# A change to a kernel

A Trainium2 kernel in Tile for eight cores. Each change is traced through the code before it is run; then its result is given, and at the end why.

## The inputs

From the reference program:

~~~python
kernel_name = 'mk_prb_d2_jaxref_r8_db9777'
~~~

The reference program's inputs, by name, type and shape, before any split over the cores:

~~~text
L0_attn_x: bfloat16 [8, 512, 128]
L0_attn_W1q: bfloat16 [128, 128]
L0_attn_b1q: bfloat16 [128]
L0_attn_W2q: bfloat16 [128, 128]
L0_attn_b2q: bfloat16 [128]
L0_attn_W1k: bfloat16 [128, 128]
L0_attn_b1k: bfloat16 [128]
L0_attn_W2k: bfloat16 [128, 128]
L0_attn_b2k: bfloat16 [128]
L0_attn_W1v: bfloat16 [128, 128]
L0_attn_b1v: bfloat16 [128]
L0_attn_W2v: bfloat16 [128, 128]
L0_attn_b2v: bfloat16 [128]
L0_attn_ln_w: bfloat16 [128]
L0_attn_ln_b: bfloat16 [128]
L0_ffn_w_gate: bfloat16 [352, 128]
L0_ffn_w_up: bfloat16 [352, 128]
L0_ffn_w_down: bfloat16 [128, 352]
L1_attn_Wq: bfloat16 [128, 1024]
L1_attn_bq: bfloat16 [1024]
L1_attn_Wk: bfloat16 [128, 64]
L1_attn_bk: bfloat16 [64]
L1_attn_Wv: bfloat16 [128, 64]
L1_attn_bv: bfloat16 [64]
L1_attn_Wo: bfloat16 [1024, 128]
L1_attn_bo: bfloat16 [128]
L1_ffn_Wg: bfloat16 [128, 8]
L1_ffn_bg: bfloat16 [8]
L1_ffn_W1: bfloat16 [8, 128, 512]
L1_ffn_b1: bfloat16 [8, 512]
L1_ffn_W2: bfloat16 [8, 512, 128]
L1_ffn_b2: bfloat16 [8, 128]
~~~

## The kernel

This version passes the check below. Lines that stand in the diff are not repeated here, as marked.

~~~python
from concourse import mybir
import concourse.bass as bass
dt = mybir.dt
F32 = dt.float32
BF = dt.bfloat16
# ... lines 6 to 11 stand in the diff
    every = ("core_a", "core_b", "hbm")
    return {
        "L0_attn_x": (every, None, None),
        "L0_ffn_w_gate": (every, None),
        "L0_ffn_w_up": (every, None),
        "L0_ffn_w_down": (every, None),
    }
def tok4(ap, b):
# ... lines 20 to 49 stand in the diff
    ve = pool.tile([128, n], F32, name="ve", tag=tag + "ve")
    rs = pool.tile([128, n], F32, name="rs", tag=tag + "rs")
    nm = pool.tile([128, n], F32, name="nm", tag=tag + "nm")
    for k in range(n):
        nc.vector.bn_stats(st[:, k, :], src(k))
        nc.vector.bn_aggr(mv[:, k, :], st[:, k, :])
    nc.vector.tensor_scalar(ve[:], mv[:, :, 1], eps, None, A.add)
    nc.gpsimd.tensor_tensor(rs[:], ve[:], mhalf[:, 0:n], A.pow)
    return mv, rs, nm
def neg_mean(nc, mv, rs, nm):
    nc.vector.scalar_tensor_tensor(nm[:], mv[:, :, 0], -1.0, rs[:], A.mult, A.mult)
def kernel(tc, ins, outs):
    nc = tc.nc
# ... lines 63 to 71 stand in the diff
        nc.sync.dma_start(out=x_sb[:], in_=ins["L0_attn_x"][0].rearrange("(b p) c -> p b c", p=128))
        wraw = wp.tile([88, 192], BF, name="wraw")
        nc.scalar.dma_start(out=wraw[0:44, 0:128], in_=ins["L0_ffn_w_gate"][:, :])
        nc.scalar.dma_start(out=wraw[44:88, 0:128], in_=ins["L0_ffn_w_up"][:, :])
        nc.scalar.dma_start(out=wraw[:, 128:192], in_=ins["L0_ffn_w_down"][:, :].flatten().rearrange("(p e) -> p e", e=64))
        w0 = {}
        for nm in ["W1q", "W1k", "W1v", "W2q", "W2k", "W2v"]:
            w0[nm] = wp.tile([128, 128], BF, name=nm)
        for nm in ["W1q", "W1k", "W1v"]:
            nc.sync.dma_start(out=w0[nm][:], in_=ins["L0_attn_" + nm][:, :])
        rows = wp.tile([16, 128], BF, name="rows")
        for i, nm in enumerate(["b1q", "b1k", "b1v", "b2q", "b2k"]):
            nc.sync.dma_start(out=rows[i:i + 1, :], in_=ins["L0_attn_" + nm][:].unsqueeze(0))
        for nm in ["W2q", "W2k", "W2v"]:
            nc.sync.dma_start(out=w0[nm][:], in_=ins["L0_attn_" + nm][:, :])
        nc.sync.dma_start(out=rows[5:13, :], in_=ins["L1_attn_bq"][:].rearrange("(j f) -> j f", f=128))
        nc.sync.dma_start(out=rows[13:14, 0:64], in_=ins["L1_attn_bk"][:].unsqueeze(0))
        nc.sync.dma_start(out=rows[13:14, 64:128], in_=ins["L1_attn_bk"][:].unsqueeze(0))
        NR = 14
        b2v_r = wp.tile([1, 128], BF, name="b2v_r")
        nc.sync.dma_start(out=b2v_r[:], in_=ins["L0_attn_b2v"][:].unsqueeze(0))
        lnw = wp.tile([128, 128], BF, name="lnw")
        nc.sync.dma_start(out=lnw[:], in_=ins["L0_attn_ln_w"][:].unsqueeze(0).to_broadcast([128, 128]))
        lnb = wp.tile([1, 128], BF, name="lnb")
        nc.sync.dma_start(out=lnb[:], in_=ins["L0_attn_ln_b"][:].unsqueeze(0))
        wk2 = wp.tile([128, 128], BF, name="wk2")
        nc.sync.dma_start(out=wk2[:, 0:64], in_=ins["L1_attn_Wk"][:, :])
        nc.sync.dma_start(out=wk2[:, 64:128], in_=ins["L1_attn_Wk"][:, :])
        wq = wp.tile([128, 1024], BF, name="wq")
        nc.sync.dma_start(out=wq[:], in_=ins["L1_attn_Wq"][:, :])
        wv = wp.tile([128, 64], BF, name="wv")
        nc.sync.dma_start(out=wv[:], in_=ins["L1_attn_Wv"][:, :])
        bv_r = wp.tile([1, 64], BF, name="bv_r")
        nc.sync.dma_start(out=bv_r[:], in_=ins["L1_attn_bv"][:].unsqueeze(0))
        wgt = wp.tile([128, 8], BF, name="wgt")
        nc.sync.dma_start(out=wgt[:], in_=ins["L1_ffn_Wg"][:, :])
        bg_r = wp.tile([1, 8], BF, name="bg_r")
        nc.sync.dma_start(out=bg_r[:], in_=ins["L1_ffn_bg"][:].unsqueeze(0))
        b2o = wp.tile([8, 128], BF, name="b2o")
        nc.sync.dma_start(out=b2o[:], in_=ins["L1_ffn_b2"][:, :])
        bo_r = wp.tile([1, 128], BF, name="bo_r")
        nc.sync.dma_start(out=bo_r[:], in_=ins["L1_attn_bo"][:].unsqueeze(0))
        b1r = wp.tile([8, 512], BF, name="b1r")
        nc.sync.dma_start(out=b1r[:], in_=ins["L1_ffn_b1"][:, :])
        mhalf = wp.tile([128, 4], F32, name="mhalf")
        V.memset(mhalf[:], -0.5)
        ones1 = wp.tile([1, 128], BF, name="ones1")
        V.memset(ones1[:], 1.0)
        onesc = wp.tile([128, 1], BF, name="onesc")
        V.memset(onesc[:], 1.0)
        cmean = wp.tile([128, 128], BF, name="cmean")
        V.memset(cmean[:], -0.125 / 256.0)
# ... lines 124 to 129 stand in the diff
        G.memset(ident[:], 0.0)
        G.affine_select(out=ident[:], in_=ident[:], compare_op=A.not_equal, fill=1.0, base=0, pattern=[[-1, 128]], channel_multiplier=1)
        identf = wp.tile([128, 128], F32, name="identf")
# ... lines 133 to 159 stand in the diff
            s1, s2 = cc.sems
            i1 = cc.remote_dma_broadcast_einops(gu_all[:], gu_my[:], remote_sem=s1, repeat="R p f -> S p R f")
# ... lines 162 to 169 stand in the diff
        for t in (wo[0:1, 0, 0:1], w1[0:1, 0, 0:1], w2[0:1, 0, 0, 0:1]):
            G.tensor_copy(t, gu_all[0:1, 0, 0:1])
# ... lines 172 to 192 stand in the diff
            ps = bank("qk0_ps")
            T.matmul(ps[:], lhsT=w0["W2" + n][:], rhs=hT[n][:], start=True, stop=True)
            qk0[n] = sb.tile([128, 512], BF, name="qk0" + n)
            S.activation(qk0[n][:], ps[:], AF.Identity, bias=cols[:, 3 + i:4 + i])
        qT0, kT0 = qk0["q"], qk0["k"]
        vps = bank("v0_ps")
        for b in range(4):
            T.matmul(vps[:, b * 128:(b + 1) * 128], lhsT=hT["v"][:, b * 128:(b + 1) * 128], rhs=w0["W2v"][:], start=True, stop=False)
# ... lines 201 to 216 stand in the diff
            n = 512 - 128 * jb
            T.matmul(ps[:, 0:n], lhsT=kT0[:, jb * 128:(jb + 1) * 128], rhs=qT0[:, jb * 128:512], start=True, stop=True)
# ... lines 219 to 298 stand in the diff
        rsum = sb.tile([128, 16, 4], F32, name="rsum")
        att = sb.tile([128, 4, 128], F32, name="att")
        pts = {}
        def qproj(j):
# ... lines 303 to 448 stand in the diff
                    hp = slice(hh * 64, hh * 64 + 64)
                    for ib in range(4):
                        c = slice(ib * 128, (ib + 1) * 128)
                        ps = two("s2_ps")
                        T.matmul(ps[:, 0, :], lhsT=qT[hp, j, c], rhs=kT[hp, :], start=True, stop=True)
                        mx = wk.tile([128, 1], F32, name="mx")
                        V.tensor_reduce(mx[:], ps[:, 0, :], X, A.max)
                        V.tensor_scalar(mx[:], mx[:], -0.125, None, A.mult)
                        p2 = wk.tile([128, 512], BF, name="p2")
                        S.activation(p2[:], ps[:, 0, :], AF.Exp, bias=mx[:], scale=0.125)
                        tp = bank("p2T_ps", BF)
                        for t in range(4):
# ... lines 461 to 487 stand in the diff
            cc.remote_dma_broadcast_einops(every[:], res[:].rearrange("p a b -> p (a b)"), remote_sem=recv, repeat="R p f -> S p R f")
            cc.wait_inc(recv, 16, acquire=[every[:]])
        nc.sync.dma_start(out=out[:, :, :].rearrange("r (p b) c -> p r b c", b=4), in_=every[:].rearrange("p r (b c) -> p r b c", c=128))
~~~

## The check

Each version is built for the chip and then run in the instruction-level simulator with its race detector on. The run must end, and the outputs must be finite and agree with the reference within bounds. A version can fail by a data race, a semaphore race, a deadlock, NaN or inf, wrong values, a read of memory that it has not written, or a refusal by the build. The simulator fills memory that was never written with NaN and refuses most reads of bytes that still belong to an earlier tile. Tile gives a tile its slot at its first write; tiles of one tag take their slots in the order in which the code first writes them, while other ready work may be reordered; a deadlock over slots is found when the kernel is built.

## Change 1, to the kernel above

~~~diff
--- before.py
+++ after.py
@@ -6,6 +6,7 @@
 A = mybir.AluOpType
 AF = mybir.ActivationFunctionType
 X = mybir.AxisListType.X
+ET = mybir.EngineType
 FR = dt.float32r
 SIXTH = (1.0 + 2.0**-17) / 6.0
 def input_shard_spec():
@@ -20,30 +21,45 @@
     return ap.rearrange("p (a b) -> p a b", b=4)[:, :, b]
 def bc(ap, n):
     return ap.unsqueeze(len(ap.shape)).to_broadcast(list(ap.shape) + [n])
-def fp4_scale(nc, pool, src, nb, tag, parts=128):
+def fp4_steps(nc, pool, src, nb, tag, scaled, parts=128):
+    n = nb * 16
+    p = slice(0, parts)
+    V = nc.vector
     amax = pool.tile([128, nb], F32, name="q_amax", tag=tag + "a")
     sc = pool.tile([128, nb], F32, name="q_sc", tag=tag + "s")
     inv = pool.tile([128, nb], F32, name="q_inv", tag=tag + "i")
-    p = slice(0, parts)
-    nc.vector.tensor_reduce(amax[p, :], src.rearrange("p (a b) -> p a b", b=16), X, A.max, apply_absolute_value=True)
-    nc.vector.tensor_scalar(sc[p, :], amax[p, :], SIXTH, 1e-12, A.mult, A.max)
-    nc.vector.reciprocal(inv[p, :], sc[p, :])
-    return sc, inv
-def fp4_round(nc, pool, src, inv, nb, tag, parts=128):
-    n = nb * 16
-    p = slice(0, parts)
-    blk = lambda t: t.rearrange("p (a b) -> p a b", b=16)
-    V = nc.vector
     xn = pool.tile([128, n], F32, name="q_xn", tag=tag + "x")
+    ex = pool.tile([128, n], dt.int32, name="q_ex", tag=tag + "b")
     c = pool.tile([128, n], BF, name="q_c", tag=tag + "c")
     t = pool.tile([128, n], BF, name="q_t", tag=tag + "t")
+    V.tensor_reduce(amax[p, :], blk(src), X, A.max, apply_absolute_value=True)
+    yield
+    V.tensor_scalar(sc[p, :], amax[p, :], SIXTH, 1e-12, A.mult, A.max)
+    yield
+    V.reciprocal(inv[p, :], sc[p, :])
+    yield
     V.tensor_tensor(blk(xn[p, :]), blk(src), bc(inv[p, :], 16), A.mult)
-    ex = pool.tile([128, n], dt.int32, name="q_ex", tag=tag + "b")
+    yield
     V.tensor_scalar(ex[p, :], xn[p, :].bitcast(dt.int32), 0x7F800000, None, A.bitwise_and)
+    yield
     V.tensor_scalar(c[p, :], ex[p, :].bitcast(F32), 1.0, 96.0, A.max, A.mult)
+    yield
     V.tensor_tensor(t[p, :], xn[p, :], c[p, :], A.add)
+    yield
     V.tensor_tensor(t[p, :], t[p, :], c[p, :], A.subtract)
-    return t
+    yield
+    for eng, dst, c0, w in scaled:
+        eng.tensor_tensor(blk(dst), blk(t[p, c0:c0 + w]), bc(sc[p, c0 // 16:(c0 + w) // 16], 16), A.mult)
+        yield
+def blk(ap):
+    return ap.rearrange("p (a b) -> p a b", b=16)
+def run(*gens, n=None):
+    gens = list(gens)
+    while gens and n != 0:
+        for g in list(gens):
+            if next(g, gens) is gens:
+                gens.remove(g)
+        n = None if n is None else n - 1
 def ln_stats(nc, pool, src, eps, mhalf, tag, n=1):
     st = pool.tile([128, n, 6], F32, name="st", tag=tag + "st")
     mv = pool.tile([128, n, 2], F32, name="mv", tag=tag + "mv")
@@ -63,9 +79,10 @@
     V, S, G, T = nc.vector, nc.scalar, nc.gpsimd, nc.tensor
     out = outs[0]
     with tc.sbuf_pool(name="w", bufs=1) as wp, tc.sbuf_pool(name="sb", bufs=1) as sb, \
-            tc.sbuf_pool(name="wk", bufs=2) as wk, tc.psum_pool(name="ps", bufs=1) as pp:
+            tc.sbuf_pool(name="wk", bufs=2) as wk, tc.psum_pool(name="ps", bufs=1) as pp, \
+            tc.manual_schedule(engines={ET.PE, ET.Activation, ET.DVE, ET.Pool}):
         def bank(name, dtype=F32):
-            return pp.tile([128, 512 if dtype == F32 else 1024], dtype, name=name, tag="b", bufs=4)
+            return pp.tile([128, 512 if dtype == F32 else 1024], dtype, name=name, tag="b", bufs=3)
         def two(name):
             return pp.tile([128, 2, 512], F32, name=name, tag="S", bufs=2)
         x_sb = wp.tile([128, 4, 128], BF, name="x_sb")
@@ -124,6 +141,11 @@
         v_aug = sb.tile([128, 4, 65], BF, name="v_aug")
         V.memset(v_aug[:], 1.0)
         g9 = sb.tile([128, 4, 8], BF, name="g9")
+        hq = [sb.tile([128, 384], BF, name="hq%d" % b) for b in range(4)]
+        for b in range(4):
+            V.memset(hq[b][:, 352:384], 0.0)
+        wdq = sb.tile([128, 384], BF, name="wdq")
+        V.memset(wdq[:, 352:384], 0.0)
         dummy = wp.tile([1, 4], F32, name="dummy")
         S.activation(dummy[:, 0:1], mhalf[0:1, 0:1], AF.Gelu)
         ident = wp.tile([128, 128], BF, name="ident")
@@ -133,27 +155,32 @@
         G.tensor_copy(identf[:], ident[:])
         identr = wp.tile([128, 128], FR, name="identr")
         G.tensor_copy(identr[:], ident[:])
+        lower = wp.tile([128, 8, 8], BF, name="lower")
+        G.memset(lower[:], 1.0)
+        G.affine_select(out=lower[:], in_=lower[:], compare_op=A.is_gt, fill=0.0, base=0, pattern=[[1, 8], [-1, 8]], channel_multiplier=0)
         maskT = wp.tile([128, 128], BF, name="maskT")
         G.memset(maskT[:], 1.0)
         G.affine_select(out=maskT[:], in_=maskT[:], compare_op=A.is_ge, fill=0.0, base=0, pattern=[[1, 128]], channel_multiplier=-1)
-        blk = lambda t: t.rearrange("p (a b) -> p a b", b=16)
         xn = sb.tile([128, 4, 128], F32, name="xn")
         xnb = sb.tile([128, 4, 128], BF, name="xnb")
         mv, rs, nm = ln_stats(nc, sb, lambda b: x_sb[:, b, :], 1e-5, mhalf, "l0", 4)
+        wgu = sb.tile([88, 128], F32, name="wgu")
+        wdn = sb.tile([88, 64], BF, name="wdn")
+        wq4 = fp4_steps(nc, sb, wraw[:], 12, "qw", [(V, wgu[:], 0, 128), (V, wdn[:], 128, 64)], parts=88)
+        run(wq4, n=6)
         neg_mean(nc, mv, rs, nm)
         for b in range(4):
             S.activation(xnb[:, b, :], x_sb[:, b, :], AF.Identity, bias=nm[:, b:b + 1], scale=rs[:, b:b + 1])
             V.tensor_scalar(xn[:, b, :], x_sb[:, b, :], mv[:, b, 0:1], rs[:, b:b + 1], A.subtract, A.mult)
-        wsc, winv = fp4_scale(nc, sb, wraw[:], 12, "qw", parts=88)
-        wt = fp4_round(nc, sb, wraw[:], winv, 12, "qw", parts=88)
-        wgu = sb.tile([88, 128], F32, name="wgu")
-        V.tensor_tensor(blk(wgu[:]), blk(wt[0:88, 0:128]), bc(wsc[0:88, 0:8], 16), A.mult)
-        wdn = sb.tile([88, 64], BF, name="wdn")
-        V.tensor_tensor(blk(wdn[:]), blk(wt[0:88, 128:192]), bc(wsc[0:88, 8:12], 16), A.mult)
+            run(wq4, n=1)
+        rps = bank("rps", BF)
+        T.transpose(rps[:, 0:NR], rows[0:NR, :], ident[0:NR, 0:NR])
+        cols = wp.tile([128, NR], F32, name="cols")
         ps = bank("wgu_ps")
         T.transpose(ps[:, 0:88], wgu[:], identf[0:88, 0:88])
         gu_my = sb.tile([128, 88], FR, name="gu_my")
         S.copy(gu_my[:], ps[:, 0:88])
+        S.copy(cols[:], rps[:, 0:NR])
         gu_all = sb.tile([128, 8, 88], FR, name="gu_all")
         wd_all = nc.dram_tensor("wd_all", [8, 88, 64], BF, kind="Internal")
         with tc.collective(replica_groups=[list(range(8))], shared_outs=[gu_all[:], wd_all[:, :, :]], sems=2) as cc:
@@ -162,8 +189,7 @@
             i2 = cc.remote_dma_broadcast_einops(wd_all[:, :, :], wdn[:], remote_sem=s2, repeat="R p f -> S R p f")
             cc.wait_inc(s1, i1, acquire=[gu_all[:]])
             cc.wait_inc(s2, i2, acquire=[wd_all[:, :, :]])
-        wdq = sb.tile([128, 352], BF, name="wdq")
-        nc.sync.dma_start(out=wdq[:], in_=wd_all[:, :, :].rearrange("r p f -> (r p f)").rearrange("(a n) -> a n", n=352))
+        nc.sync.dma_start(out=wdq[:, 0:352], in_=wd_all[:, :, :].rearrange("r p f -> (r p f)").rearrange("(a n) -> a n", n=352))
         wo = wp.tile([128, 8, 128], BF, name="wo")
         w1 = wp.tile([128, 8, 512], BF, name="w1")
         w2 = wp.tile([128, 8, 4, 128], BF, name="w2")
@@ -172,21 +198,21 @@
         nc.sync.dma_start(out=wo[:], in_=ins["L1_attn_Wo"][:, :].rearrange("(j p) f -> p j f", p=128))
         nc.sync.dma_start(out=w1[:], in_=ins["L1_ffn_W1"][:, :, :].rearrange("e f h -> f e h"))
         nc.sync.dma_start(out=w2[:], in_=ins["L1_ffn_W2"][:, :, :].rearrange("e (p c) f -> p e c f", c=4))
-        rps = bank("rps", BF)
-        T.transpose(rps[:, 0:NR], rows[0:NR, :], ident[0:NR, 0:NR])
-        cols = wp.tile([128, NR], F32, name="cols")
-        S.copy(cols[:], rps[:, 0:NR])
+        xq = sb.tile([128, 4, 128], F32, name="xq")
+        half = lambda t, g: t[:, 2 * g:2 * g + 2, :].rearrange("p a b -> p (a b)")
+        run(*[fp4_steps(nc, sb, half(xn, g), 16, "qx%d" % g, [(V, half(xq, g), 0, 256)]) for g in range(2)])
         ps = bank("xnT_ps", BF)
         for b in range(4):
             T.transpose(ps[:, b * 128:(b + 1) * 128], xnb[:, b, :], ident[:])
         xnT = sb.tile([128, 512], BF, name="xnT")
         S.copy(xnT[:], ps[:, 0:512])
-        hT = {}
+        hT, hps = {}, {}
         for i, n in enumerate("qkv"):
-            ps = bank("h_ps")
-            T.matmul(ps[:], lhsT=w0["W1" + n][:], rhs=xnT[:], start=True, stop=True)
+            hps[n] = bank("h_ps")
+            T.matmul(hps[n][:], lhsT=w0["W1" + n][:], rhs=xnT[:], start=True, stop=True)
+        for i, n in enumerate("qkv"):
             hT[n] = sb.tile([128, 512], BF, name="h" + n)
-            S.activation(hT[n][:], ps[:], AF.Gelu, bias=cols[:, i:i + 1])
+            S.activation(hT[n][:], hps[n][:], AF.Gelu, bias=cols[:, i:i + 1])
         S.activation(dummy[:, 1:2], hT["v"][0:1, 0:1], AF.Silu)
         qk0 = {}
         for i, n in enumerate("qk"):
@@ -201,16 +227,19 @@
             T.matmul(vps[:, b * 128:(b + 1) * 128], lhsT=ones1[:], rhs=b2v_r[:], start=False, stop=True)
         v0 = sb.tile([128, 4, 128], BF, name="v0")
         S.copy(v0[:].rearrange("p a b -> p (a b)"), vps[:])
-        xq = sb.tile([128, 4, 128], F32, name="xq")
-        xf = xn[:].rearrange("p a b -> p (a b)")
-        xsc, xinv = fp4_scale(nc, sb, xf, 32, "qx")
-        xt = fp4_round(nc, sb, xf, xinv, 32, "qx")
-        V.tensor_tensor(blk(xq[:].rearrange("p a b -> p (a b)")), blk(xt[:]), bc(xsc[:], 16), A.mult)
+        xqT = sb.tile([128, 512], FR, name="xqT")
         ps = bank("xqT_ps")
         for b in range(4):
             T.transpose(ps[:, b * 128:(b + 1) * 128], xq[:, b, :], identf[:])
-        xqT = sb.tile([128, 512], FR, name="xqT")
         S.copy(xqT[:], ps[:])
+        gus, sgs = {}, {}
+        def gate_up(b):
+            gus[b] = two("gu")
+            T.matmul(gus[b][:, 0, 0:352], lhsT=xqT[:, b * 128:(b + 1) * 128], rhs=gu_all[:, :, 0:44], start=True, stop=True)
+            T.matmul(gus[b][:, 1, 0:352], lhsT=xqT[:, b * 128:(b + 1) * 128], rhs=gu_all[:, :, 44:88], start=True, stop=True)
+        def silu(b):
+            sgs[b] = wk.tile([128, 352], F32, name="sg")
+            S.activation(sgs[b][:], gus[b][:, 0, 0:352], AF.Silu)
         sT = sb.tile([128, 4, 512], BF, name="sT")
         for jb in range(4):
             ps = bank("s0_ps")
@@ -219,80 +248,100 @@
             V.tensor_tensor(sT[:, jb, jb * 128:(jb + 1) * 128], ps[:, 0:128], maskT[:], A.mult)
             if n > 128:
                 S.copy(sT[:, jb, (jb + 1) * 128:512], ps[:, 128:n])
-        o0 = bank("o0_ps")
+        gate_up(0)
+        gate_up(1)
+        silu(0)
+        silu(1)
+        o0 = pp.tile([128, 512], F32, name="o0_ps", tag="fin", bufs=1)
         on = sb.tile([128, 4, 128], F32, name="on")
         for ib in range(4):
             for jb in range(ib + 1):
                 T.matmul(o0[:, ib * 128:(ib + 1) * 128], lhsT=sT[:, jb, ib * 128:(ib + 1) * 128], rhs=v0[:, jb, :], start=(jb == 0), stop=(jb == ib))
         mv, rs, nm = ln_stats(nc, sb, lambda b: o0[:, b * 128:(b + 1) * 128], 1e-5 * 128 * 256, mhalf, "l0o", 4)
-        neg_mean(nc, mv, rs, nm)
-        for ib in range(4):
-            S.activation(on[:, ib, :], o0[:, ib * 128:(ib + 1) * 128], AF.Identity, bias=nm[:, ib:ib + 1], scale=rs[:, ib:ib + 1])
-        G.tensor_tensor(on[:], on[:], lnw[:].unsqueeze(1).to_broadcast([128, 4, 128]), A.mult)
-        hq = {}
-        for b in range(4):
-            gu = two("gu")
-            T.matmul(gu[:, 0, 0:352], lhsT=xqT[:, b * 128:(b + 1) * 128], rhs=gu_all[:, :, 0:44], start=True, stop=True)
-            T.matmul(gu[:, 1, 0:352], lhsT=xqT[:, b * 128:(b + 1) * 128], rhs=gu_all[:, :, 44:88], start=True, stop=True)
-            sg = wk.tile([128, 352], F32, name="sg")
-            S.activation(sg[:], gu[:, 0, 0:352], AF.Silu)
-            h = wk.tile([128, 352], F32, name="h")
-            V.tensor_tensor(h[:], sg[:], gu[:, 1, 0:352], A.mult)
-            hsc, hinv = fp4_scale(nc, wk, h[:], 22, "qh")
-            ht = fp4_round(nc, wk, h[:], hinv, 22, "qh")
-            hq[b] = wk.tile([128, 352], BF, name="hq", bufs=4)
-            G.tensor_tensor(blk(hq[b][:]), blk(ht[:]), bc(hsc[:], 16), A.mult)
         ps = bank("wdT_ps", BF)
         wdT = sb.tile([128, 3, 128], BF, name="wdT")
-        for a, n in ((0, 128), (1, 128), (2, 96)):
-            T.transpose(ps[0:n, a * 128:(a + 1) * 128], wdq[:, a * 128:a * 128 + n], ident[:])
-        S.copy(wdT[:, 0:2, :].rearrange("p a b -> p (a b)"), ps[:, 0:256])
-        S.copy(wdT[0:96, 2, :], ps[0:96, 256:384])
-        S.activation(dummy[:, 2:3], sg[0:1, 0:1], AF.Exp)
-        hqT = sb.tile([128, 3, 512], BF, name="hqT")
+        for a in range(3):
+            T.transpose(ps[:, a * 128:(a + 1) * 128], wdq[:, a * 128:(a + 1) * 128], ident[:])
+        wdT_ps = ps
         x1 = sb.tile([128, 4, 128], F32, name="x1")
         xn2 = sb.tile([128, 4, 128], BF, name="xn2")
         xT = sb.tile([128, 512], BF, name="xT")
         kT = sb.tile([128, 512], BF, name="kT")
         qT = sb.tile([128, 8, 512], BF, name="qT")
         nb = sb.tile([128, 1], F32, name="nb")
-        for b in range(4):
-            c = slice(b * 128, (b + 1) * 128)
+        hqT = [sb.tile([128, 3, 128], BF, name="hqT%d" % b) for b in range(4)]
+        def hquant(b, last):
+            h = wk.tile([128, 352], F32, name="h")
+            V.tensor_tensor(h[:], sgs[b][:], gus[b][:, 1, 0:352], A.mult)
+            yield
+            yield from fp4_steps(nc, wk, h[:], 22, "qh", [(last, hq[b][:, 0:352], 0, 352)])
+        dps = {}
+        def down0(b):
             ps = bank("hT_ps", BF)
-            for a, n in ((0, 128), (1, 128), (2, 96)):
-                T.transpose(ps[0:n, a * 128:(a + 1) * 128], hq[b][:, a * 128:a * 128 + n], ident[:])
-            S.copy(hqT[:, 0:2, c], ps[:, 0:256].rearrange("p (a b) -> p a b", b=128))
-            S.copy(hqT[0:96, 2, c], ps[0:96, 256:384])
-            dps = bank("d_ps")
-            T.matmul(dps[:, 0:128], lhsT=ident[:], rhs=x_sb[:, b, :], start=True, stop=False)
-            T.matmul(dps[:, 0:128], lhsT=ones1[:], rhs=lnb[:], start=False, stop=False)
-            for a, n in ((0, 128), (1, 128), (2, 96)):
-                T.matmul(dps[:, 0:128], lhsT=hqT[0:n, a, c], rhs=wdT[0:n, a, :], start=False, stop=(a == 2))
-            V.tensor_tensor(x1[:, b, :], dps[:, 0:128], on[:, b, :], A.add)
-            mv, rs, nm = ln_stats(nc, wk, lambda k: x1[:, b, :], 1e-5, mhalf, "l1")
-            V.tensor_scalar(xn2[:, b, :], x1[:, b, :], mv[:, 0, 0:1], rs[:], A.subtract, A.mult)
+            for a in range(3):
+                T.transpose(ps[:, a * 128:(a + 1) * 128], hq[b][:, a * 128:(a + 1) * 128], ident[:])
+            S.copy(hqT[b][:].rearrange("p a b -> p (a b)"), ps[:, 0:384])
+            dps[b] = bank("d_ps")
+            T.matmul(dps[b][:, 0:128], lhsT=ident[:], rhs=x_sb[:, b, :], start=True, stop=False)
+            T.matmul(dps[b][:, 0:128], lhsT=ones1[:], rhs=lnb[:], start=False, stop=False)
+            for a in range(3):
+                T.matmul(dps[b][:, 0:128], lhsT=hqT[b][:, a, :], rhs=wdT[:, a, :], start=False, stop=(a == 2))
+        lns = {}
+        def norm1(g):
+            for b in (2 * g, 2 * g + 1):
+                V.tensor_tensor(x1[:, b, :], dps[b][:, 0:128], on[:, b, :], A.add)
+            lns[g] = ln_stats(nc, wk, lambda k: x1[:, 2 * g + k, :], 1e-5, mhalf, "l1", 2)
+        def front(g):
+            mv, rs, nm = lns[g]
             ps = bank("xT_ps", BF)
-            T.transpose(ps[:, 0:128], xn2[:, b, :], ident[:])
-            S.copy(xT[:, c], ps[:, 0:128])
-            if b % 2:
-                c = slice((b - 1) * 128, (b + 1) * 128)
-                ps = bank("k_ps")
-                T.matmul(ps[:, 0:256], lhsT=wk2[:], rhs=xT[:, c], start=True, stop=True)
-                T.matmul(ps[:, 256:512], lhsT=wq[:, 0:128], rhs=xT[:, c], start=True, stop=True)
-                V.tensor_scalar(kT[:, c], ps[:, 0:256], cols[:, 13:14], None, A.add)
-                S.activation(qT[:, 0, c], ps[:, 256:512], AF.Identity, bias=cols[:, 5:6])
-            if b == 1:
-                smp = two("smp")
-                T.matmul(smp[:, 0, 0:256], lhsT=qT[0:64, 0, 0:128], rhs=kT[0:64, 0:256], start=True, stop=True)
-                T.matmul(smp[:, 1, 0:256], lhsT=qT[64:128, 0, 0:128], rhs=kT[64:128, 0:256], start=True, stop=True)
-                rm = sb.tile([128, 2], F32, name="rm")
-                V.tensor_reduce(rm[:], smp[:, :, 0:256], X, A.max)
-                rmb = sb.tile([128, 2], BF, name="rmb")
-                V.tensor_copy(rmb[:], rm[:])
-                nbp = bank("nb_ps")
-                T.matmul(nbp[:, 0:1], lhsT=cmean[:], rhs=rmb[:, 0:1], start=True, stop=False)
-                T.matmul(nbp[:, 0:1], lhsT=cmean[:], rhs=rmb[:, 1:2], start=False, stop=True)
-                V.tensor_scalar(nb[:], nbp[:, 0:1], 20.0, None, A.subtract)
+            for k in range(2):
+                b = 2 * g + k
+                V.tensor_scalar(xn2[:, b, :], x1[:, b, :], mv[:, k, 0:1], rs[:, k:k + 1], A.subtract, A.mult)
+                T.transpose(ps[:, k * 128:(k + 1) * 128], xn2[:, b, :], ident[:])
+            c = slice(g * 256, (g + 1) * 256)
+            S.copy(xT[:, c], ps[:, 0:256])
+            kps = bank("k_ps")
+            qps = bank("q0_ps")
+            T.matmul(kps[:, 0:256], lhsT=wk2[:], rhs=xT[:, c], start=True, stop=True)
+            T.matmul(qps[:, 0:256], lhsT=wq[:, 0:128], rhs=xT[:, c], start=True, stop=True)
+            V.tensor_scalar(kT[:, c], kps[:, 0:256], cols[:, 13:14], None, A.add)
+            S.activation(qT[:, 0, c], qps[:, 0:256], AF.Identity, bias=cols[:, 5:6])
+        q0, q1 = hquant(0, G), hquant(1, G)
+        run(q0, q1, n=4)
+        neg_mean(nc, mv, rs, nm)
+        for ib in range(4):
+            S.activation(on[:, ib, :], o0[:, ib * 128:(ib + 1) * 128], AF.Identity, bias=nm[:, ib:ib + 1], scale=rs[:, ib:ib + 1])
+        S.copy(wdT[:].rearrange("p a b -> p (a b)"), wdT_ps[:, 0:384])
+        G.tensor_tensor(on[:], on[:], lnw[:].unsqueeze(1).to_broadcast([128, 4, 128]), A.mult)
+        gate_up(2)
+        gate_up(3)
+        silu(2)
+        silu(3)
+        S.activation(dummy[:, 2:3], sgs[3][0:1, 0:1], AF.Exp)
+        run(q0, q1)
+        down0(0)
+        down0(1)
+        q2, q3 = hquant(2, G), hquant(3, V)
+        run(q2, q3, n=5)
+        norm1(0)
+        run(q2, q3, n=2)
+        front(0)
+        run(q2, q3)
+        down0(2)
+        down0(3)
+        smp = two("smp")
+        T.matmul(smp[:, 0, 0:256], lhsT=qT[0:64, 0, 0:128], rhs=kT[0:64, 0:256], start=True, stop=True)
+        T.matmul(smp[:, 1, 0:256], lhsT=qT[64:128, 0, 0:128], rhs=kT[64:128, 0:256], start=True, stop=True)
+        rm = sb.tile([128, 2], F32, name="rm")
+        V.tensor_reduce(rm[:], smp[:, :, 0:256], X, A.max)
+        rmb = sb.tile([128, 2], BF, name="rmb")
+        V.tensor_copy(rmb[:], rm[:])
+        norm1(1)
+        nbp = bank("nb_ps")
+        T.matmul(nbp[:, 0:1], lhsT=cmean[:], rhs=rmb[:, 0:1], start=True, stop=False)
+        T.matmul(nbp[:, 0:1], lhsT=cmean[:], rhs=rmb[:, 1:2], start=False, stop=True)
+        V.tensor_scalar(nb[:], nbp[:, 0:1], 20.0, None, A.subtract)
+        front(1)
         ao = sb.tile([128, 4, 1024], BF, name="ao")
         aoT = sb.tile([128, 8, 512], BF, name="aoT")
         sums = sb.tile([128, 16, 4], F32, name="sums")
@@ -303,146 +352,177 @@
             ps = bank("q_ps")
             T.matmul(ps[:], lhsT=wq[:, j * 128:(j + 1) * 128], rhs=xT[:], start=True, stop=True)
             V.tensor_scalar(qT[:, j, :], ps[:], cols[:, 5 + j:6 + j], None, A.add)
-        def scores(j):
-            pts[j] = []
-            for t in range(4):
-                ps = two("s_ps")
-                for hh in range(2):
-                    T.matmul(ps[:, hh, :], lhsT=kT[hh * 64:hh * 64 + 64, t * 128:(t + 1) * 128], rhs=qT[hh * 64:hh * 64 + 64, j, :], start=True, stop=True)
-                pt = wk.tile([128, 2, 512], BF, name="pt", tag="pt", bufs=10)
-                S.activation(pt[:], ps[:], AF.Exp, bias=nb[:], scale=0.125)
-                pts[j].append(pt)
-        def av(j):
+        def scores(j, t):
+            ps = two("s_ps")
             for hh in range(2):
-                ops = bank("o_ps")
-                ov = ops[:, 0:260].rearrange("p (a b) -> p a b", b=65)
-                for ib in range(4):
-                    for t in range(4):
-                        T.matmul(ov[:, ib, :], lhsT=pts[j][t][:, hh, ib * 128:(ib + 1) * 128], rhs=v_aug[:, t, :], start=(t == 0), stop=(t == 3))
-                hd = 2 * j + hh
-                V.tensor_copy(sums[:, hd, :], ov[:, :, 64])
-                V.reciprocal(rsum[:, hd, :], sums[:, hd, :])
-                V.tensor_tensor(ao[:, :, hd * 64:(hd + 1) * 64], ov[:, :, 0:64], bc(rsum[:, hd, :], 64), A.mult)
-        def rest(fin):
-            T.matmul(fin[:], lhsT=ones1[:], rhs=bo_r[:].unsqueeze(1).to_broadcast([1, 4, 128]), start=True, stop=False)
-            for b in range(4):
-                T.matmul(fin[:, b * 128:(b + 1) * 128], lhsT=tok4(x1T[:], b), rhs=identr[:], start=False, stop=False)
-                T.matmul(fin[:, b * 128:(b + 1) * 128], lhsT=gT[:, b * 128:(b + 1) * 128], rhs=b2o[:], start=False, stop=False)
-        def wo_mm(j, fin):
+                T.matmul(ps[:, hh, :], lhsT=kT[hh * 64:hh * 64 + 64, t * 128:(t + 1) * 128], rhs=qT[hh * 64:hh * 64 + 64, j, :], start=True, stop=True)
+            pt = wk.tile([128, 2, 512], BF, name="pt", tag="pt", bufs=10)
+            S.activation(pt[:], ps[:], AF.Exp, bias=nb[:], scale=0.125)
+            pts[j, t] = pt
+        def av(j, hh):
+            ops = bank("o_ps")
+            ov = ops[:, 0:260].rearrange("p (a b) -> p a b", b=65)
+            for ib in range(4):
+                for t in range(4):
+                    T.matmul(ov[:, ib, :], lhsT=pts[j, t][:, hh, ib * 128:(ib + 1) * 128], rhs=v_aug[:, t, :], start=(t == 0), stop=(t == 3))
+            hd = 2 * j + hh
+            V.tensor_copy(sums[:, hd, :], ov[:, :, 64])
+            V.reciprocal(rsum[:, hd, :], sums[:, hd, :])
+            V.tensor_tensor(ao[:, :, hd * 64:(hd + 1) * 64], ov[:, :, 0:64], bc(rsum[:, hd, :], 64), A.mult)
+        def ao_t(j):
             tp = bank("aoT_ps", BF)
             for b in range(4):
                 T.transpose(tp[:, b * 128:(b + 1) * 128], ao[:, b, j * 128:(j + 1) * 128], ident[:])
             V.tensor_copy(aoT[:, j, :], tp[:, 0:512])
+        def wo_mm(j, fin):
             for b in range(4):
                 T.matmul(fin[:, b * 128:(b + 1) * 128], lhsT=tok4(aoT[:, j, :], b), rhs=wo[:, j, :], start=False, stop=(j == 7 and b == 3))
-        scores(0)
-        vp = bank("v_ps")
-        for b in range(4):
-            T.matmul(vp[:, b * 64:(b + 1) * 64], lhsT=xT[:, b * 128:(b + 1) * 128], rhs=wv[:], start=True, stop=False)
-            T.matmul(vp[:, b * 64:(b + 1) * 64], lhsT=ones1[:], rhs=bv_r[:], start=False, stop=True)
-        V.tensor_copy(v_aug[:, :, 0:64], vp[:, 0:256].rearrange("p (a b) -> p a b", b=64))
-        qproj(1)
-        scores(1)
-        qproj(2)
-        lg = bank("lg_ps")
-        for b in range(4):
-            T.matmul(lg[:, b * 8:(b + 1) * 8], lhsT=tok4(xT[:], b), rhs=wgt[:], start=True, stop=False)
-            T.matmul(lg[:, b * 8:(b + 1) * 8], lhsT=ones1[:], rhs=bg_r[:], start=False, stop=True)
-        lgv = lg[:, 0:32].rearrange("p (a b) -> p a b", b=8)
-        gm = sb.tile([128, 4], F32, name="gm")
-        V.tensor_reduce(gm[:], lgv, X, A.max)
-        gz = sb.tile([128, 4, 8], F32, name="gz")
-        V.tensor_tensor(gz[:], lgv, bc(gm[:], 8), A.subtract)
-        ge = sb.tile([128, 4, 8], F32, name="ge")
-        S.activation(ge[:], gz[:], AF.Exp)
-        gs = sb.tile([128, 4], F32, name="gs")
-        V.tensor_reduce(gs[:], ge[:], X, A.add)
-        V.reciprocal(gs[:], gs[:])
-        gp = sb.tile([128, 4, 8], F32, name="gp")
-        V.tensor_tensor(gp[:], ge[:], bc(gs[:], 8), A.mult)
-        rank = sb.tile([128, 4, 8], F32, name="rank")
-        V.memset(rank[:], 0.0)
-        cmp = sb.tile([128, 4, 8], F32, name="cmp")
-        for e in range(8):
-            if e > 0:
-                V.tensor_tensor(cmp[:, :, 0:e], gp[:, :, e:e + 1].to_broadcast([128, 4, e]), gp[:, :, 0:e], A.is_gt)
-            V.tensor_tensor(cmp[:, :, e:8], gp[:, :, e:e + 1].to_broadcast([128, 4, 8 - e]), gp[:, :, e:8], A.is_ge)
-            V.memset(cmp[:, :, e:e + 1], 0.0)
-            V.tensor_tensor(rank[:], rank[:], cmp[:], A.add)
-        gsel = sb.tile([128, 4, 8], F32, name="gsel")
-        V.scalar_tensor_tensor(gsel[:], rank[:], 1.5, gp[:], A.is_lt, A.mult)
-        gs2 = sb.tile([128, 4], F32, name="gs2")
-        V.tensor_reduce(gs2[:], gsel[:], X, A.add)
-        V.tensor_scalar(gs2[:], gs2[:], 1e-8, None, A.add)
-        V.reciprocal(gs2[:], gs2[:])
+        def fin_x1(fin):
+            T.matmul(fin, lhsT=ones1[:], rhs=bo_r[:].unsqueeze(1).to_broadcast([1, 4, 128]), start=True, stop=False)
+            for b in range(4):
+                T.matmul(fin[:, b * 128:(b + 1) * 128], lhsT=tok4(x1T[:], b), rhs=identr[:], start=False, stop=False)
+        def fin_b2(fin):
+            for b in range(4):
+                T.matmul(fin[:, b * 128:(b + 1) * 128], lhsT=gT[:, b * 128:(b + 1) * 128], rhs=b2o[:], start=False, stop=False)
+        def vproj():
+            vp = bank("v_ps")
+            for b in range(4):
+                T.matmul(vp[:, b * 64:(b + 1) * 64], lhsT=xT[:, b * 128:(b + 1) * 128], rhs=wv[:], start=True, stop=False)
+                T.matmul(vp[:, b * 64:(b + 1) * 64], lhsT=ones1[:], rhs=bv_r[:], start=False, stop=True)
+            V.tensor_copy(v_aug[:, :, 0:64], vp[:, 0:256].rearrange("p (a b) -> p a b", b=64))
         gate = sb.tile([128, 4, 8], F32, name="gate")
-        V.tensor_tensor(gate[:], gsel[:], bc(gs2[:], 8), A.mult)
-        V.tensor_copy(g9[:], gate[:])
-        av(0)
-        qproj(3)
-        scores(2)
+        def gating():
+            lg = bank("lg_ps")
+            for b in range(4):
+                T.matmul(lg[:, b * 8:(b + 1) * 8], lhsT=tok4(xT[:], b), rhs=wgt[:], start=True, stop=False)
+                T.matmul(lg[:, b * 8:(b + 1) * 8], lhsT=ones1[:], rhs=bg_r[:], start=False, stop=True)
+            lgv = lg[:, 0:32].rearrange("p (a b) -> p a b", b=8)
+            gm = sb.tile([128, 4], F32, name="gm")
+            V.tensor_reduce(gm[:], lgv, X, A.max)
+            yield
+            gz = sb.tile([128, 4, 8], F32, name="gz")
+            V.tensor_tensor(gz[:], lgv, bc(gm[:], 8), A.subtract)
+            yield
+            ge = sb.tile([128, 4, 8], F32, name="ge")
+            S.activation(ge[:], gz[:], AF.Exp)
+            yield
+            gs = sb.tile([128, 4], F32, name="gs")
+            V.tensor_reduce(gs[:], ge[:], X, A.add)
+            yield
+            V.reciprocal(gs[:], gs[:])
+            yield
+            gp = sb.tile([128, 4, 8], F32, name="gp")
+            V.tensor_tensor(gp[:], ge[:], bc(gs[:], 8), A.mult)
+            yield
+            other = gp[:].unsqueeze(2).to_broadcast([128, 4, 8, 8])
+            mine = gp[:].unsqueeze(3).to_broadcast([128, 4, 8, 8])
+            gt = sb.tile([128, 4, 8, 8], BF, name="gt")
+            V.tensor_tensor(gt[:], other, mine, A.is_gt)
+            yield
+            eq = sb.tile([128, 4, 8, 8], BF, name="eq")
+            V.tensor_tensor(eq[:], other, mine, A.is_equal)
+            yield
+            V.tensor_tensor(eq[:], eq[:], lower[:].unsqueeze(1).to_broadcast([128, 4, 8, 8]), A.mult)
+            yield
+            V.tensor_tensor(gt[:], gt[:], eq[:], A.add)
+            yield
+            rank = sb.tile([128, 4, 8], F32, name="rank")
+            V.tensor_reduce(rank[:], gt[:], X, A.add)
+            yield
+            gsel = sb.tile([128, 4, 8], F32, name="gsel")
+            V.scalar_tensor_tensor(gsel[:], rank[:], 1.5, gp[:], A.is_lt, A.mult)
+            yield
+            gs2 = sb.tile([128, 4], F32, name="gs2")
+            V.tensor_reduce(gs2[:], gsel[:], X, A.add)
+            yield
+            V.tensor_scalar(gs2[:], gs2[:], 1e-8, None, A.add)
+            yield
+            V.reciprocal(gs2[:], gs2[:])
+            yield
+            V.tensor_tensor(gate[:], gsel[:], bc(gs2[:], 8), A.mult)
+            yield
+            V.tensor_copy(g9[:], gate[:])
+            yield
+            tp = bank("gT_ps", BF)
+            for b in range(4):
+                T.transpose(tp[0:8, b * 128:(b + 1) * 128], g9[:, b, :], ident[:])
+            V.tensor_copy(gT[:], tp[0:8, 0:512])
+            yield
         gT = sb.tile([8, 512], BF, name="gT")
-        tp = bank("gT_ps", BF)
-        for b in range(4):
-            T.transpose(tp[0:8, b * 128:(b + 1) * 128], g9[:, b, :], ident[:])
-        V.tensor_copy(gT[:], tp[0:8, 0:512])
-        ps = bank("x1T_ps")
-        for b in range(4):
-            T.transpose(ps[:, b * 128:(b + 1) * 128], x1[:, b, :], identf[:])
         x1T = sb.tile([128, 512], FR, name="x1T")
-        V.tensor_copy(x1T[:], ps[:])
-        ps = bank("b1T_ps", BF)
         b1T = wp.tile([128, 4, 8], F32, name="b1T")
-        for cc in range(4):
-            T.transpose(ps[:, cc * 8:cc * 8 + 8], b1r[:, :].rearrange("e (p c) -> e p c", c=4)[:, :, cc], ident[0:8, 0:8])
-        V.tensor_copy(b1T[:].rearrange("p a b -> p (a b)"), ps[:, 0:32])
-        fin = bank("fin_ps")
-        rest(fin)
-        wo_mm(0, fin)
-        for j in range(1, 8):
-            if j < 5:
-                qproj(j + 3)
-            if j < 6:
-                scores(j + 2)
-            av(j)
-            wo_mm(j, fin)
-        V.tensor_copy(att[:], fin[:].rearrange("p (a b) -> p a b", b=128))
-        smm = sb.tile([128, 2], F32, name="smm")
-        sflat = sums[:].rearrange("p a b -> p (a b)")
-        V.tensor_reduce(smm[:, 0:1], sflat, X, A.min)
-        V.tensor_reduce(smm[:, 1:2], sflat, X, A.max)
-        okl = sb.tile([128, 1], F32, name="okl")
-        V.tensor_scalar(okl[:], smm[:, 0:1], 1e-30, None, A.is_ge)
-        okb = sb.tile([128, 1], BF, name="okb")
-        V.scalar_tensor_tensor(okb[:], smm[:, 1:2], 1e30, okl[:], A.is_le, A.mult)
-        ps = bank("flag_ps")
-        T.matmul(ps[0:1, 0:1], lhsT=okb[:], rhs=onesc[:], start=True, stop=True)
-        flag = sb.tile([1, 1], dt.int32, name="flag")
-        V.tensor_copy(flag[:], ps[0:1, 0:1])
+        def x1_t():
+            ps = bank("x1T_ps")
+            for b in range(4):
+                T.transpose(ps[:, b * 128:(b + 1) * 128], x1[:, b, :], identf[:])
+            V.tensor_copy(x1T[:], ps[:])
+        def b1_t():
+            ps = bank("b1T_ps", BF)
+            for cc in range(4):
+                T.transpose(ps[:, cc * 8:cc * 8 + 8], b1r[:, :].rearrange("e (p c) -> e p c", c=4)[:, :, cc], ident[0:8, 0:8])
+            V.tensor_copy(b1T[:].rearrange("p a b -> p (a b)"), ps[:, 0:32])
+        gating_steps = gating()
+        fin = None
+        for s in range(32):
+            j, t = divmod(s, 4)
+            scores(j, t)
+            if s == 0:
+                qproj(1)
+                vproj()
+            elif s == 1:
+                qproj(2)
+            elif s == 2:
+                x1_t()
+            elif s == 3:
+                b1_t()
+            if j > 0:
+                if t == 0:
+                    if j == 2:
+                        fin = pp.tile([128, 512], F32, name="fin", tag="fin", bufs=1)
+                        fin_x1(fin[:])
+                    if j > 1:
+                        wo_mm(j - 2, fin)
+                    av(j - 1, 0)
+                elif t == 1:
+                    av(j - 1, 1)
+                elif t == 2:
+                    if j < 6:
+                        qproj(j + 2)
+                else:
+                    ao_t(j - 1)
+            if s > 1:
+                run(gating_steps, n=1)
+            if s == 25:
+                run(gating_steps)
+                fin_b2(fin)
         acc = sb.tile([128, 4, 128], F32, name="acc")
         res = sb.tile([128, 4, 128], BF, name="res")
-        hts = {}
-        def up(e):
-            hts[e] = wk.tile([128, 4, 512], BF, name="ht", tag="ht", bufs=3)
-            for cc in range(4):
-                if cc % 2 == 0:
-                    ups = two("up_ps")
-                T.matmul(ups[:, cc % 2, :], lhsT=w1[:, e, :].rearrange("f (p c) -> f p c", c=4)[:, :, cc], rhs=xT[:], start=True, stop=True)
-                S.activation(hts[e][:, cc, :], ups[:, cc % 2, :], AF.Gelu_apprx_tanh, bias=b1T[:, cc, e:e + 1])
-        def down(e):
-            yps = bank("y_ps")
-            dst = res if e == 7 else acc
-            for b in range(4):
-                for cc in range(4):
-                    T.matmul(yps[:, b * 128:(b + 1) * 128], lhsT=tok4(hts[e][:, cc, :], b), rhs=w2[:, e, cc, :], start=(cc == 0), stop=(cc == 3))
+        hts, yps = {}, {}
+        def up(u):
+            ups = two("up_ps")
+            e, h = divmod(u, 2)
+            hts[u] = wk.tile([128, 2, 512], BF, name="ht", tag="ht", bufs=4)
+            for k in range(2):
+                T.matmul(ups[:, k, :], lhsT=w1[:, e, :].rearrange("f (p c) -> f p c", c=4)[:, :, 2 * h + k], rhs=xT[:], start=True, stop=True)
+            for k in range(2):
+                S.activation(hts[u][:, k, :], ups[:, k, :], AF.Gelu_apprx_tanh, bias=b1T[:, 2 * h + k, e:e + 1])
+        def down(u):
+            e, h = divmod(u, 2)
+            if h == 0:
+                yps[e] = bank("y_ps") if e < 7 else pp.tile([128, 512], F32, name="y7_ps", tag="fin", bufs=1)
+            for k in range(2):
+                for b in range(4):
+                    T.matmul(yps[e][:, b * 128:(b + 1) * 128], lhsT=tok4(hts[u][:, k, :], b), rhs=w2[:, e, 2 * h + k, :], start=(h == 0 and k == 0 and b == 0), stop=(h == 1 and k == 1 and b == 3))
+        def add_expert(e, dst):
             for b in range(4):
                 if e == 0:
-                    V.tensor_scalar(acc[:, b, :], yps[:, b * 128:(b + 1) * 128], gate[:, b, e:e + 1], None, A.mult)
+                    V.tensor_scalar(dst[:, b, :], yps[e][:, b * 128:(b + 1) * 128], gate[:, b, e:e + 1], None, A.mult)
                 else:
-                    V.scalar_tensor_tensor(dst[:, b, :], yps[:, b * 128:(b + 1) * 128], gate[:, b, e:e + 1], acc[:, b, :], A.mult, A.add)
+                    V.scalar_tensor_tensor(dst[:, b, :], yps[e][:, b * 128:(b + 1) * 128], gate[:, b, e:e + 1], acc[:, b, :], A.mult, A.add)
         def true_max_attention():
-            fin2 = pp.tile([128, 512], F32, name="fin2", tag="b", bufs=4)
-            rest(fin2)
+            fin2 = two("fin2")[:, 0, :]
+            fin_x1(fin2)
+            fin_b2(fin2)
             for j in range(8):
                 for hh in range(2):
                     hd = 2 * j + hh
@@ -461,27 +541,52 @@
                             T.transpose(tp[:, t * 128:(t + 1) * 128], p2[:, t * 128:(t + 1) * 128], ident[:])
                         p2T = wk.tile([128, 512], BF, name="p2T")
                         V.tensor_copy(p2T[:], tp[:, 0:512])
-                        o2 = bank("o2_ps")
+                        o2 = ps[:, 1, :]
                         for t in range(4):
                             T.matmul(o2[:, 0:65], lhsT=p2T[:, t * 128:(t + 1) * 128], rhs=v_aug[:, t, :], start=(t == 0), stop=(t == 3))
                         rz = wk.tile([128, 1], F32, name="rz")
                         V.reciprocal(rz[:], o2[:, 64:65])
                         V.tensor_scalar(ao[:, ib, hd * 64:(hd + 1) * 64], o2[:, 0:64], rz[:], None, A.mult)
+                ao_t(j)
                 wo_mm(j, fin2)
-            V.tensor_copy(att[:], fin2[:].rearrange("p (a b) -> p a b", b=128))
+            V.tensor_copy(att[:], fin2.rearrange("p (a b) -> p a b", b=128))
         up(0)
-        for e in range(7):
-            if e < 6:
-                up(e + 1)
-            down(e)
-            if e == 5:
-                ok = nc.values_load(flag[0:1, 0:1], min_val=0, max_val=128)
-                with tc.If(ok < 128):
-                    true_max_attention()
-                V.tensor_tensor(acc[:], acc[:], att[:], A.add)
-            if e == 6:
-                up(7)
-        down(7)
+        wo_mm(6, fin)
+        av(7, 0)
+        up(1)
+        av(7, 1)
+        smm = sb.tile([128, 2], F32, name="smm")
+        sflat = sums[:].rearrange("p a b -> p (a b)")
+        V.tensor_reduce(smm[:, 0:1], sflat, X, A.min)
+        V.tensor_reduce(smm[:, 1:2], sflat, X, A.max)
+        okl = sb.tile([128, 1], F32, name="okl")
+        V.tensor_scalar(okl[:], smm[:, 0:1], 1e-30, None, A.is_ge)
+        okb = sb.tile([128, 1], BF, name="okb")
+        V.scalar_tensor_tensor(okb[:], smm[:, 1:2], 1e30, okl[:], A.is_le, A.mult)
+        down(0)
+        up(2)
+        ao_t(7)
+        down(1)
+        add_expert(0, acc)
+        flp = bank("flag_ps")
+        T.matmul(flp[0:1, 0:1], lhsT=okb[:], rhs=onesc[:], start=True, stop=True)
+        flag = sb.tile([1, 1], dt.int32, name="flag")
+        V.tensor_copy(flag[:], flp[0:1, 0:1])
+        up(3)
+        wo_mm(7, fin)
+        V.tensor_copy(att[:], fin[:].rearrange("p (a b) -> p a b", b=128))
+        for u in range(4, 16):
+            up(u)
+            down(u - 2)
+            if u % 2:
+                add_expert(u // 2 - 1, acc)
+        down(14)
+        down(15)
+        ok = nc.values_load(flag[0:1, 0:1], min_val=0, max_val=128)
+        with tc.If(ok < 128):
+            true_max_attention()
+        V.tensor_tensor(acc[:], acc[:], att[:], A.add)
+        add_expert(7, res)
         every = sb.tile([128, 8, 512], BF, name="every")
         with tc.collective(replica_groups=[list(range(8))], shared_outs=[every[:]], sems=1) as cc:
             (recv,) = cc.sems
~~~

### Trace

1. Hunks in diff order.
- `ET` is a new name for the engine types.
- `fp4_scale` and `fp4_round` become the generator `fp4_steps` (tags `tag`+a,s,i,x,b,c,t); `blk` and `run` become module functions.
- `tc.manual_schedule` fixes the order of PE, Activation, DVE and Pool. Tag "b" drops from 4 slots to 3.
- New `hq0..3`, padded `wdq` [128,384] and `lower`. The weight quantisation interleaves with `xn`; `cols` moves up.
- `xq` is made in two halves; three `h_ps` are live together; `gate_up` and `silu` are split out.
- `o0` moves to tag "fin". `hquant`, `down0`, `norm1` and `front` replace the per-block loop.
- A 32-step loop holds scores, av, projections and `gating`. Experts go in half units `up(u)`/`down(u)`, with `y7_ps` in "fin".
- The fallback branch reuses tag "S", and the flag test moves to the end.

2. PSUM space. Tag "b" has 3 slots of 2 KiB, "S" has 2 slots of 4 KiB, and "fin" has 1 slot of 2 KiB. That is 3 + 4 + 1 = 8 banks, exactly the 16 KiB per partition the Trainium skill gives. It fits.

3. Does `run` count steps correctly? `run(wq4, n=6)` issues amax, sc, inv, xn, ex, c. The block loop calls `run(wq4, n=1)` four times: t add, t subtract, `wgu`, `wdn`. Both products are therefore issued before `T.transpose(ps[:, 0:88], wgu[:], ...)`. Slices agree: 128 columns with `sc[p, 0:8]`, then 64 with `sc[p, 8:12]`. For the halves of `xn`, n = 256 and nb = 16; for h, n = 352 and nb = 22. The sequence of operations is the old one, so the rounding is unchanged.

4. Early "b" slots in fixed order. `rps` and `wgu_ps` take two, and `S.copy(gu_my...)` and `S.copy(cols...)` free them. `xnT_ps` is freed by `S.copy(xnT...)`, which the first h matmul needs anyway. Three `h_ps` fill all three slots. The next `qk0_ps` waits for the Gelu of q, which stands earlier on Activation and needs only `hps` and `cols`. No cycle.

5. The tag "S" tiles. `gate_up(0)` and `gate_up(1)` take both slots. `gate_up(2)` needs slot 0 back, whose last readers are `silu(0)` and the first step of `hquant(0)`. Both are issued before it, since `run(q0, q1, n=4)` does h, amax, sc, inv. `sg` has bufs=2, and `sgs[2]` waits on the same h product. Closed the same way.

6. Tag "b" around `down0`. `wdT_ps` is written before `gate_up(2)` and freed by `S.copy(wdT...)` ahead of `down0(0)`. Call the slots A, B, C: hT0=A, d0=B, hT1=C, d1=A once `hqT[0]` is copied. `d0` and `d1` wait for `norm1(0)`, preceded on DVE by the first five steps of q2 and q3, which need only `sgs` and `gus`. `xT_ps` takes C; `k_ps` and `q0_ps` take freed ones. `down0(2)` and `down0(3)` repeat this; then `nb_ps` and `front(1)` follow `norm1(1)`. No instruction waits on a later one.

7. DVE against Pool. `neg_mean` waits for the pow on Pool, which stands before the `on` product there. That product waits for Activation, which waits for `neg_mean`, already issued on DVE. hq0 and hq1 follow on Pool. `norm1(0)`'s pow stands before hq2, and `front(0)`'s `xn2` waits for it. For the "qh" tags the second pair waits on reads by the completed first pair. The chain always points backward.

8. Are the padded columns written? `V.memset(hq[b][:, 352:384], 0.0)` and the one for `wdq` precede the full 128-column transposes; 0:352 come from the `scaled` product and the DMA. 8·88·64 = 45056 = 128·352, so `wdq` is full. The pad adds 0·0.

9. Is the new rank equal to the old? `lower` keeps 1 where i − j > 0. `gt[i, j]` is gp[j] > gp[i], and `eq` counts ties for j < i. The old loop counted strictly greater, plus ties from e to higher indices: the same. Operands have three free dimensions of 4, 8, 8; the skill's vector page names three 3-D patterns for the two-tensor form. Whether that count leaves out the partition axis is not spelled out, but its SBUF page's 4-D layout leaves room for three free dimensions after dim 0.

10. The 32-step loop. At s=0 come `qproj(1)` and `vproj`; `av(0, 0)` is at s=4. At s=4j+2, `qproj(j+2)` precedes its use at s=4j+8. At s=8 `fin` starts, after `o0`'s last read and after `x1T` at s=2. At s=31 `ao_t(6)` runs. `pt`: before `av(j-1, 1)` at s=4j+1, tiles 4j−4 to 4j+1 are live, six of ten. `gating` runs one step per s from 2; its eighteenth, `gT`, falls at s=19, before `fin_b2` at s=25. `lg` lives only from s=2 to s=3.

11. The experts. `up(4)` needs the `ht` of u=0, read by `down(0)`, issued earlier. `y_e` covers `down(2e)` and `down(2e+1)`; at u=5 `add_expert(1)` follows `down(3)`, and at u=15 `add_expert(6)` follows `down(13)`. `y7_ps` takes "fin" at `down(14)`, after `V.tensor_copy(att[:], fin...)`. Order holds.

12. Does `start=(h == 0 and k == 0 and b == 0)` leave b=1..3 unsafe? The first matmul clears the written bits of the whole 2 KiB bank in all four quadrants. The first writes at b=1..3 find clear bits and overwrite; k=1 and h=1 accumulate. The Trainium skill's PSUM page lists this idiom for groups with disjoint columns. Values stand.

13. The fallback branch. `fin2` holds one "S" slot, `s2_ps` the other. `o2 = ps[:, 1, :]` is a second bank of the same tile, so the start flag does not touch scores. All `up` tiles have been read by then, and "b" has free slots. `y7_ps` lies apart. `ao_t(j)` is present before `wo_mm(j, fin2)`.

14. Bank conflicts. `k_ps` and `q0_ps` are separate banks for DVE and Activation. Both matmuls of `up` precede its activations. Shared banks such as `s0_ps` are serialised by Tile within a tensor.

15. Weighing. No cycle, unwritten read or changed value was found. The riskiest new access is the expert accumulation with one start per bank, closed by the whole-bank clear in step 12. Remaining doubt lies in how the builder treats the `If` inside `manual_schedule` and the slot waits under a fixed order; a deadlock would be the likeliest failure. The forecast is a pass.

Verdict before the run: it passes the check (chance of passing: 77 in 100).

### Result

The version passed the check.

## Why change 1 passed

A near version deadlocked:

~~~text
concourse.bass_interp.DeadlockException: Deadlock detected!
Tile p2T_ps_1581 (needed by I-1563, BassTileConditionalBlock from kernel.py::586) is waiting for a slot of tag 'b' of pool 'ps' (bufs=3); only 1 of that tag's slots is held (by y_ps_1532), but this control-flow block can't start until as many are free as its body uses.
If the tiles on a line above must be live at the same time, raise bufs= for their tag or give some of them another tag.
Core 0, ins I-2999, InstTensorTensor from kernel.py::588 deadlocked waiting for instruction I-2998, InstTensorCopy from kernel.py::552 to complete in instruction I-2999
[cut]
~~~

From that version to this one:

~~~diff
--- before.py
+++ after.py
@@ -379,5 +379,5 @@
                 T.matmul(fin[:, b * 128:(b + 1) * 128], lhsT=tok4(aoT[:, j, :], b), rhs=wo[:, j, :], start=False, stop=(j == 7 and b == 3))
         def fin_x1(fin):
-            T.matmul(fin[:], lhsT=ones1[:], rhs=bo_r[:].unsqueeze(1).to_broadcast([1, 4, 128]), start=True, stop=False)
+            T.matmul(fin, lhsT=ones1[:], rhs=bo_r[:].unsqueeze(1).to_broadcast([1, 4, 128]), start=True, stop=False)
             for b in range(4):
                 T.matmul(fin[:, b * 128:(b + 1) * 128], lhsT=tok4(x1T[:], b), rhs=identr[:], start=False, stop=False)
@@ -480,5 +480,5 @@
                     if j == 2:
                         fin = pp.tile([128, 512], F32, name="fin", tag="fin", bufs=1)
-                        fin_x1(fin)
+                        fin_x1(fin[:])
                     if j > 1:
                         wo_mm(j - 2, fin)
@@ -510,5 +510,5 @@
             e, h = divmod(u, 2)
             if h == 0:
-                yps[e] = bank("y_ps")
+                yps[e] = bank("y_ps") if e < 7 else pp.tile([128, 512], F32, name="y7_ps", tag="fin", bufs=1)
             for k in range(2):
                 for b in range(4):
@@ -521,5 +521,5 @@
                     V.scalar_tensor_tensor(dst[:, b, :], yps[e][:, b * 128:(b + 1) * 128], gate[:, b, e:e + 1], acc[:, b, :], A.mult, A.add)
         def true_max_attention():
-            fin2 = pp.tile([128, 512], F32, name="fin2", tag="fin", bufs=1)
+            fin2 = two("fin2")[:, 0, :]
             fin_x1(fin2)
             fin_b2(fin2)
@@ -550,5 +550,5 @@
                 ao_t(j)
                 wo_mm(j, fin2)
-            V.tensor_copy(att[:], fin2[:].rearrange("p (a b) -> p a b", b=128))
+            V.tensor_copy(att[:], fin2.rearrange("p (a b) -> p a b", b=128))
         up(0)
         wo_mm(6, fin)
~~~

The near version broke at the block under `tc.If(ok < 128)`. `add_expert(7, res)` stands after it, so the PSUM tile of expert 7 is still live when the block starts. The message gives the deciding rule: a control-flow block cannot start until as many slots of a tag are free as its body uses for tiles first written in it.

In the near version `yps[e] = bank("y_ps")` put expert 7 in tag `b` as well. The message names `y_ps_1532` as the one held slot of three. Two free slots did not suffice, so the body evidently claims all three, through `p2T_ps` and `aoT_ps`. The block waited for a slot that only the later `add_expert(7, res)` would release, while `V.tensor_tensor(acc[:], acc[:], att[:], A.add)` stands between them: it is I-2999, at line 588, two lines below the block's line 586.

Here `pp.tile([128, 512], F32, name="y7_ps", tag="fin", bufs=1)` moves that tile out of `b`; the last other `b` tile, expert 6's, is read by `add_expert(6, acc)` before the block. `fin` has one slot, which `y7_ps` now holds across the block, so `fin2` could not stay there: `two("fin2")[:, 0, :]` takes one of two `S` slots and `s2_ps` the other. Both are free, because every `up` tile has been read by its activations.

On a chip. No chip run of this version is shown, and a pass in the simulator leaves that open.

The trace in hindsight. The deciding step is 13: it sets `y7_ps` apart and puts `fin2` and `s2_ps` in the two `S` slots. Its "has free slots" misses the rule: the near run had two free `b` slots and still got stuck. It did not show that all three are free, and step 15 ranked expert accumulation as the riskiest access, though it did name the `If` and the slot waits as the remaining doubt and a deadlock as the likeliest failure.

Step 6 is false in "need only `sgs` and `gus`": the third step writes `q_sc`, whose two `qh` slots the Pool products of `hq[0]` and `hq[1]` must first release. Step 7 supplies that wait. The other counts hold on recounting: eight banks, eighteen gating steps ending at s=19, six of ten `pt` tiles. The result settles step 15's doubt about `If` under a fixed order, and step 9's about three free dimensions, for the build and simulator only.

To carry over. When work is moved around a Tile conditional block, count for each tag the slots its body uses for tiles first written in it and compare them with the slots still held by tiles whose last use comes after the block.
